# A change to a kernel

A Trainium2 kernel in Tile. Each change is traced through the code before it is run; then its result is given, and at the end why.

## The inputs

The reference program's inputs, by name, type and shape:

~~~text
x: float32 [4, 96, 64, 64]
L0_conv_ln_g: float32 [2, 96]
L0_conv_ln_b: float32 [2, 96]
L0_conv_in_w: float32 [2, 96, 384]
L0_conv_conv_w: float32 [2, 192, 4]
L0_conv_conv_b: float32 [2, 192]
L0_conv_xproj_w: float32 [2, 192, 38]
L0_conv_dt_w: float32 [2, 6, 192]
L0_conv_dt_b: float32 [2, 192]
L0_conv_A_log: float32 [2, 192, 16]
L0_conv_Dp: float32 [2, 192]
L0_conv_out_w: float32 [2, 192, 96]
L0_conv_gp_w: float32 [96, 96]
L0_conv_gp_b: float32 [96]
L0_conv_fus_w: float32 [96, 192]
L0_conv_fus_b: float32 [96]
L0_conv_bn_g: float32 [96]
L0_conv_bn_b: float32 [96]
L1_conv_in_w_a: float32 [192, 96]
L1_conv_conv_w_a: float32 [96, 1, 3, 3]
L1_conv_conv_b_a: float32 [96]
L1_conv_xproj_w_a: float32 [4, 22, 96]
L1_conv_dt_w_a: float32 [4, 96, 6]
L1_conv_dt_b_a: float32 [4, 96]
L1_conv_A_logs_a: float32 [384, 8]
L1_conv_Ds_a: float32 [384]
L1_conv_ln_g_a: float32 [96]
L1_conv_ln_b_a: float32 [96]
L1_conv_out_w_a: float32 [96, 96]
L1_conv_in_w_b: float32 [192, 96]
L1_conv_conv_w_b: float32 [96, 1, 3, 3]
L1_conv_conv_b_b: float32 [96]
L1_conv_xproj_w_b: float32 [4, 22, 96]
L1_conv_dt_w_b: float32 [4, 96, 6]
L1_conv_dt_b_b: float32 [4, 96]
L1_conv_A_logs_b: float32 [384, 8]
L1_conv_Ds_b: float32 [384]
L1_conv_ln_g_b: float32 [96]
L1_conv_ln_b_b: float32 [96]
L1_conv_out_w_b: float32 [96, 96]
L2_attn_w1: float32 [192, 96]
L2_attn_bn1_gamma: float32 [192]
L2_attn_bn1_beta: float32 [192]
L2_attn_bn1_mean: float32 [192]
L2_attn_bn1_var: float32 [192]
L2_attn_r: float32 [192, 192]
L2_attn_i: float32 [192, 192]
L2_attn_rb: float32 [192]
L2_attn_ib: float32 [192]
L2_attn_w2: float32 [96, 192]
L2_attn_bn2_gamma: float32 [96]
L2_attn_bn2_beta: float32 [96]
L2_attn_bn2_mean: float32 [96]
L2_attn_bn2_var: float32 [96]
L2_ffn_W1: float32 [384, 96]
L2_ffn_b1: float32 [384]
L2_ffn_W2: float32 [96, 384]
L2_ffn_b2: float32 [96]
L3_attn_Wqkv: float32 [96, 288]
L3_attn_bqkv: float32 [288]
L3_attn_Wff: float32 [96, 96]
L3_attn_bff: float32 [96]
L3_ffn_W1: float32 [384, 96]
L3_ffn_b1: float32 [384]
L3_ffn_W2: float32 [96, 384]
L3_ffn_b2: float32 [96]
~~~

## The kernel

This version passes the check below.

~~~python
from contextlib import ExitStack
import numpy as np
import concourse.bass as bass
import concourse.tile as tile
from concourse import mybir
from concourse._compat import with_exitstack
F32 = mybir.dt.float32
F16 = mybir.dt.float16
F8 = mybir.dt.float8e5
AF = mybir.ActivationFunctionType
ALU = mybir.AluOpType
PSUM = bass.MemoryType.PSUM
DRAM = bass.MemoryType.DRAM
NB, C, HW, L = 4, 96, 64, 4096
T, W = 1024, 512
NT, NW = L // T, L // W
DIN, NS0, RK = 192, 16, 6
NS1, NDIR = 8, 4
HID = 192
NF = 64
NHEAD, HD = 6, 16
FF = 384
EPS = 1e-5
def shape_constants():
    f = np.float32
    out = {}
    out["c_ident"] = np.eye(128, dtype=f)
    out["c_mean"] = np.full((C, 1), 1.0 / C, f)
    out["c_center"] = np.eye(C, dtype=f) - np.full((C, C), 1.0 / C, f)
    g = np.arange(C) // 3
    out["c_group"] = ((g[:, None] == g[None, :]) / 3.0).astype(f)
    hd = np.arange(C) // HD
    out["c_heads"] = ((hd[:, None] == hd[None, :]) * HD**-0.5).astype(f)
    p = np.arange(128)
    for name, n, ch in (("0", NS0, p % 8), ("1", NS1, p // NS1)):
        dl = 128 // n
        sel = np.zeros((C, C // dl, 128), f)
        for j in range(C // dl):
            sel[j * dl + ch, j, p] = 1.0
        out["c_sel" + name] = sel
        out["c_red" + name] = np.ascontiguousarray(sel.transpose(2, 1, 0))
    a = np.arange(NF, dtype=np.float64)
    th = 2 * np.pi * np.outer(a, a) / NF
    fwd = np.concatenate([np.cos(th), -np.sin(th)], 1) / NF
    out["c_fwd"] = np.concatenate([fwd, fwd], 0).astype(f)
    inv = np.block([[np.cos(th), -np.sin(th)], [-np.sin(th), -np.cos(th)]]) / NF
    out["c_inv"] = inv.astype(f)
    ph = 2 * np.pi * ((a[:, None, None] * (a[None, :, None] + NF * a[None, None, :])) % (NF * NF)) / (NF * NF)
    co, si = np.cos(ph), np.sin(ph)
    out["c_twid"] = np.concatenate(
        [np.concatenate([co, -si], 2), np.concatenate([si, co], 2)], 0
    ).astype(f)
    return out
V96 = {}
_n = 0
for _name, _k in (
    ("ln_g", 2), ("ln_b", 2), ("conv_b", 4), ("dt_b", 4), ("Dp", 4),
    ("gp_b", 1), ("fus_b", 1), ("bn_g", 1), ("bn_b", 1),
    ("s_conv_b", 2), ("s_dt_b", 8), ("s_Ds", 8), ("s_ln_g", 2), ("s_ln_b", 2),
    ("g1", 2), ("be1", 2), ("m1", 2), ("v1", 2), ("rd", 2), ("id", 2), ("rb", 2), ("ib", 2),
    ("g2", 1), ("be2", 1), ("m2", 1), ("v2", 1), ("fb2a", 1), ("fb2b", 1), ("bff", 1),
):
    V96[_name] = (_n, _k)
    _n += _k
NV96 = _n
def arrange(w):
    o = {}
    def cols(a):
        return np.asarray(a).reshape(-1, C).T
    def halves(a):
        return np.asarray(a).reshape(-1, 2, C).transpose(2, 0, 1).reshape(C, -1)
    v = {}
    p = "L0_conv_"
    v["ln_g"], v["ln_b"] = cols(w[p + "ln_g"]), cols(w[p + "ln_b"])
    v["conv_b"], v["dt_b"], v["Dp"] = halves(w[p + "conv_b"]), halves(w[p + "dt_b"]), halves(w[p + "Dp"])
    for n in ("gp_b", "fus_b", "bn_g", "bn_b"):
        v[n] = cols(w[p + n])
    q = "L1_conv_"
    s = ("_a", "_b")
    def both(n, f):
        return np.concatenate([f(w[q + n + x]) for x in s], 1)
    v["s_conv_b"] = both("conv_b", cols)
    v["s_dt_b"], v["s_Ds"] = both("dt_b", cols), both("Ds", cols)
    v["s_ln_g"], v["s_ln_b"] = both("ln_g", cols), both("ln_b", cols)
    r = "L2_attn_"
    for n, src in (("g1", "bn1_gamma"), ("be1", "bn1_beta"), ("m1", "bn1_mean"), ("v1", "bn1_var"),
                   ("rb", "rb"), ("ib", "ib")):
        v[n] = halves(w[r + src])
    v["rd"], v["id"] = halves(np.diagonal(w[r + "r"])), halves(np.diagonal(w[r + "i"]))
    for n, src in (("g2", "bn2_gamma"), ("be2", "bn2_beta"), ("m2", "bn2_mean"), ("v2", "bn2_var")):
        v[n] = cols(w[r + src])
    v["fb2a"], v["fb2b"] = cols(w["L2_ffn_b2"]), cols(w["L3_ffn_b2"])
    v["bff"] = cols(w["L3_attn_bff"])
    o["w_v96"] = np.concatenate([v[n] for n in V96], 1)
    o["w_in0"] = w[p + "in_w"].transpose(1, 0, 2)
    o["w_conv0"] = np.broadcast_to(w[p + "conv_w"].transpose(0, 2, 1)[None], (C + 1, 2, 4, DIN))
    o["w_bc0"] = w[p + "xproj_w"][:, :, RK:].reshape(2, 2, C, 2 * NS0).transpose(2, 0, 1, 3)
    o["w_xdt0"] = w[p + "xproj_w"][:, :, :RK].transpose(2, 0, 1)
    o["w_dt0"] = w[p + "dt_w"].transpose(1, 0, 2)
    o["w_alog0"] = w[p + "A_log"].reshape(2, DIN // 8, 8, NS0).transpose(3, 2, 0, 1).reshape(128, 2, DIN // 8)
    o["w_out0"] = w[p + "out_w"].reshape(2, 2, C, C).transpose(2, 0, 1, 3)
    o["w_gp"] = w[p + "gp_w"].T
    o["w_fus"] = w[p + "fus_w"].reshape(C, 2, C).transpose(2, 1, 0)
    o["w_in1"] = np.stack([w[q + "in_w" + x].T for x in s], 1)
    xq = np.stack([w[q + "xproj_w" + x] for x in s], 0)
    o["w_conv1"] = np.broadcast_to(
        np.stack([w[q + "conv_w" + x].reshape(C, 9).T for x in s], 0)[None], (C, 2, 9, C)
    )
    o["w_bc1"] = xq[:, :, RK:].transpose(3, 0, 1, 2)
    o["w_xdt1"] = xq[:, :, :RK].transpose(2, 0, 1, 3)
    o["w_dt1"] = np.stack([w[q + "dt_w" + x] for x in s], 0).transpose(3, 0, 1, 2)
    o["w_alog1"] = np.stack(
        [w[q + "A_logs" + x].reshape(NDIR, C * NS1 // 128, 128) for x in s], 0
    ).transpose(3, 0, 1, 2)
    o["w_out1"] = np.stack([w[q + "out_w" + x].T for x in s], 1)
    o["w_w1"] = w[r + "w1"].reshape(2, C, C).transpose(1, 0, 2)
    o["w_w2"] = w[r + "w2"].T.reshape(2, C, C).transpose(1, 0, 2)
    o["w_f1"] = np.stack([w[k + "W1"].T for k in ("L2_ffn_", "L3_ffn_")], 1)
    o["w_f2"] = np.stack([w[k + "W2"].T.reshape(3, 128, C) for k in ("L2_ffn_", "L3_ffn_")], 0).transpose(2, 0, 1, 3)
    o["w_fb1"] = np.stack([w[k + "b1"].reshape(3, 128) for k in ("L2_ffn_", "L3_ffn_")], 0).transpose(2, 0, 1)
    wq = np.concatenate([w["L3_attn_Wqkv"], w["L3_attn_bqkv"][None]], 0)
    o["w_q"] = wq[:, :C].T
    o["w_kv"] = wq[:, C:]
    o["w_ff"] = w["L3_attn_Wff"]
    return {n: np.ascontiguousarray(a) for n, a in o.items()}
class Common:
    def __init__(self, ctx, tc, w):
        nc = self.nc = tc.nc
        self.tc = tc
        self.w = w
        cp = self.cp = ctx.enter_context(tc.tile_pool(name="common", bufs=1))
        nc.scalar.preload_act_table_set("exp_and_others")
        self.v96 = self.load(cp, "w_v96")
        self.mean_w = self.load(cp, "c_mean")
        self.center_w = self.load(cp, "c_center")
        self.ident = self.load(cp, "c_ident")
        self.mhalf = cp.tile([128, T // 128], F32, name="mhalf")
        nc.vector.memset(self.mhalf, -0.5)
    def load(self, pool, name):
        src = self.w[name]
        t = pool.tile(list(src.shape), F32, name=name)
        self.nc.sync.dma_start(out=t, in_=src)
        return t
    def vec(self, name, i=0):
        at, n = V96[name]
        return self.v96[:, at + i:at + i + 1]
    def vecs(self, name):
        at, n = V96[name]
        return self.v96[:, at:at + n]
    def rsqrt(self, pool, src, eps, name):
        nc = self.nc
        p, n = src.shape
        ve = pool.tile([p, n], F32, tag=name + "_e", name=name + "_e")
        nc.vector.tensor_scalar(ve, src, eps, None, ALU.add)
        rs = pool.tile([p, n], F32, tag=name, name=name)
        nc.gpsimd.tensor_tensor(rs, ve, self.mhalf[:p, 0:n], ALU.pow)
        return rs
    def layer_norm(self, wk, ps, x, out):
        nc = self.nc
        width = x.shape[1]
        d = wk.tile([C, width], F32, tag="ln_d", name="ln_d", bufs=1)
        sq = wk.tile([C, width], F32, tag="ln_sq", name="ln_sq", bufs=1)
        n = width // 128
        vps = ps.tile([128, n], F32, tag="mm", name="ln_var")
        for at in range(0, width, W):
            cs = slice(at, at + W)
            mps = ps.tile([C, W], F32, tag="mm", name="ln_cent")
            nc.tensor.matmul(mps, self.center_w, x[:, cs], start=True, stop=True)
            nc.scalar.activation(sq[:, cs], mps, AF.Square)
            nc.scalar.copy(d[:, cs], mps)
            for j in range(at // 128, (at + W) // 128):
                nc.tensor.matmul(
                    vps[:, j:j + 1], sq[:, j * 128:(j + 1) * 128], self.mean_w, start=True, stop=True
                )
        rs = self.rsqrt(wk, vps, EPS, "ln_rs")
        for at in range(0, width, W):
            cs = slice(at, at + W)
            rps = ps.tile([C, W], F32, tag="mm", name="ln_rstd")
            for j in range(W // 128):
                q = at // 128 + j
                nc.tensor.matmul(
                    rps[:, j * 128:(j + 1) * 128], rs[:, q:q + 1].to_broadcast([128, C]), self.ident,
                    start=True, stop=True,
                )
            if out.dtype == F8:
                nc.vector.tensor_tensor(out[:, cs], d[:, cs], rps, ALU.mult, saturate=False)
            else:
                nc.vector.tensor_tensor(out[:, cs], d[:, cs], rps, ALU.mult)
class Scan:
    def __init__(self, k, wk, rep, ps, n_state, red, sel=None):
        self.k, self.nc = k, k.nc
        self.wk, self.rep, self.ps, self.red, self.sel = wk, rep, ps, red, sel
        self.ns, self.dl = n_state, 128 // n_state
        self.count = 0
    def spread_states(self, src):
        if self.ns == NS0:
            return bass.AP(src.tensor, src.offset, [(T, self.ns), (0, self.dl), (1, T)])
        return bass.AP(src.tensor, src.offset, [(0, self.dl), (T, self.ns), (1, T)])
    def spread_channels(self, src, j):
        at = src.offset + j * self.dl * T
        if self.ns == NS0:
            return bass.AP(src.tensor, at, [(0, self.ns), (T, self.dl), (1, T)])
        return bass.AP(src.tensor, at, [(T, self.dl), (0, self.ns), (1, T)])
    def states(self, dram):
        bc = self.wk.tile([128, 2, T], F32, tag="bc", name="bc")
        for m in range(2):
            self.nc.sync.dma_start(out=bc[:, m, :], in_=self.spread_states(dram[m * self.ns:(m + 1) * self.ns, :]))
        return bc
    def chunk(self, j, acol, delta, du_dram, delta_dram, bc, init, keep, yps, first, last, rev):
        nc = self.nc
        da = self.rep.tile([128, T], F32, tag="sc_a", name="sc_a")
        for at in range(0, T, W):
            cs = slice(at, at + W)
            dps = self.ps.tile([128, W], F32, tag="rep", name="rep_d", bufs=3)
            nc.tensor.matmul(dps, self.sel[:, j, :], delta[:, cs], start=True, stop=True)
            nc.scalar.activation(da[:, cs], dps, AF.Exp, scale=acol)
        h = self.rep.tile([128, T], F32, tag="sc_h", name="sc_h")
        nc.sync.dma_start(out=h, in_=self.spread_channels(du_dram, j))
        on = nc.gpsimd if self.count % 3 == 0 else nc.vector
        self.count += 1
        on.tensor_tensor(h, h, bc[:, 0, :], ALU.mult)
        if rev:
            nc.vector.tensor_tensor_scan(h[:, ::-1], da[:, ::-1], h[:, ::-1], init, ALU.mult, ALU.add)
        else:
            nc.vector.tensor_tensor_scan(h, da, h, init, ALU.mult, ALU.add)
        if keep is not None:
            nc.scalar.copy(keep, h[:, 0:1] if rev else h[:, T - 1:T])
        nc.gpsimd.tensor_tensor(h, h, bc[:, 1, :], ALU.mult)
        for at in range(0, T, W):
            cs = slice(at, at + W)
            nc.tensor.matmul(yps[:, cs], self.red[:, j, :], h[:, cs], start=first, stop=last)
@with_exitstack
def stage_mamba(ctx: ExitStack, k: Common, x: bass.AP, mid: bass.AP, bn: bass.AP):
    nc, tc = k.nc, k.tc
    wp = ctx.enter_context(tc.tile_pool(name="m_w", bufs=1))
    wk = ctx.enter_context(tc.tile_pool(name="m_wk", bufs=2))
    rep = ctx.enter_context(tc.tile_pool(name="m_rep", bufs=4))
    dr = ctx.enter_context(tc.tile_pool(name="m_dr", bufs=3, space=DRAM))
    ps = ctx.enter_context(tc.tile_pool(name="m_ps", bufs=3, space=PSUM))
    NCH = C // 8
    bc_w = k.load(wp, "w_bc0")
    xdt = k.load(wp, "w_xdt0")
    dt_w = k.load(wp, "w_dt0")
    acol = k.load(wp, "w_alog0")
    out_w = k.load(wp, "w_out0")
    gp_w = k.load(wp, "w_gp")
    fus_w = k.load(wp, "w_fus")
    red = k.load(wp, "c_red0")
    sc = Scan(k, wk, rep, ps, NS0, red, k.load(wp, "c_sel0"))
    nc.scalar.activation(acol, acol, AF.Exp)
    nc.vector.tensor_scalar(acol, acol, -1.0, None, ALU.mult)
    wdt = wp.tile([C, 2, 2, DIN], F32, name="wdt0")
    conv_w = wp.tile([C + 1, 2, 4, DIN], F32, name="conv_w0")
    z_w = wp.tile([C + 1, 2, DIN], F32, name="z_w0")
    dp_w = wp.tile([C, 2, 2, C], F32, name="dp_w0")
    with tc.tile_pool(name="m_ld", bufs=1) as ld:
        in_w = k.load(ld, "w_in0")
        taps = k.load(ld, "w_conv0")
        gl = ld.tile([C, C + 1], F32, name="gl")
        for i in range(2):
            for q in range(2):
                pw = ps.tile([C, DIN], F32, tag="mm", name="wdt_ps")
                nc.tensor.matmul(pw, xdt[:, i, q * C:(q + 1) * C], dt_w[:, i, :], start=True, stop=True)
                nc.vector.tensor_copy(wdt[:, i, q, :], pw)
                nc.vector.tensor_scalar(dp_w[:, i, q, :], k.ident[:C, :C], k.vec("Dp", i * 2 + q), None, ALU.mult)
            nc.vector.tensor_scalar(gl[:, 0:C], k.ident[:C, :C], k.vec("ln_g", i), None, ALU.mult)
            nc.vector.tensor_copy(gl[:, C:C + 1], k.vec("ln_b", i))
            pw = ps.tile([C + 1, 2 * DIN], F32, tag="mm", name="in_ps")
            nc.tensor.matmul(pw, gl, in_w[:, i, :], start=True, stop=True)
            for tap in range(4):
                nc.vector.tensor_tensor(conv_w[:, i, tap, :], pw[:, 0:DIN], taps[:, i, tap, :], ALU.mult)
            nc.vector.tensor_copy(z_w[:, i, :], pw[:, DIN:2 * DIN])
    stats = wp.tile([C, NB * L // W, 6], F32, name="bn_stats")
    hns = []
    for i in range(2):
        hn = wp.tile([C + 1, T + 3], F32, name="hn%d" % i)
        nc.vector.memset(hn[C:C + 1, :], 1.0)
        hns.append(hn)
    def before(i, t, s, hn, hn_prev):
        if t == 0:
            nc.vector.memset(hn[:, 0:3], 0.0)
        else:
            nc.vector.tensor_copy(hn[:, 0:3], hn_prev[:, T:T + 3])
        k.layer_norm(wk, ps, s, hn[0:C, 3:3 + T])
        xc = wk.tile([C, 2, T], F32, tag="xc", name="xc")
        sz = wk.tile([C, 2, T], F32, tag="sz", name="sz")
        delta = wk.tile([C, 2, T], F32, tag="delta", name="delta")
        bcs = wk.tile([2 * NS0, T], F32, tag="bcs", name="bcs")
        for q in range(2):
            for at in range(0, T, W):
                pz = ps.tile([C, W], F32, tag="mm", name="xc_ps")
                for tap in range(4):
                    nc.tensor.matmul(
                        pz, conv_w[:, i, tap, q * C:(q + 1) * C], hn[:, at + tap:at + tap + W],
                        start=tap == 0, stop=tap == 3,
                    )
                nc.scalar.activation(xc[:, q, at:at + W], pz, AF.Silu, bias=k.vec("conv_b", i * 2 + q))
        for q in range(2):
            for at in range(0, T, W):
                pz = ps.tile([C, W], F32, tag="mm", name="z_ps")
                nc.tensor.matmul(
                    pz, z_w[:, i, q * C:(q + 1) * C], hn[:, 3 + at:3 + at + W], start=True, stop=True
                )
                nc.scalar.activation(sz[:, q, at:at + W], pz, AF.Silu)
        for at in range(0, T, W):
            pb = ps.tile([2 * NS0, W], F32, tag="mm", name="bc_ps")
            for kk in range(2):
                nc.tensor.matmul(pb, bc_w[:, i, kk, :], xc[:, kk, at:at + W], start=kk == 0, stop=kk == 1)
            nc.scalar.copy(bcs[:, at:at + W], pb)
        bcd = dr.tile([2 * NS0, T], F32, tag="bcd", name="bcd")
        nc.sync.dma_start(out=bcd, in_=bcs)
        dds = []
        for q in range(2):
            for at in range(0, T, W):
                pd = ps.tile([C, W], F32, tag="mm", name="dt_ps")
                for kk in range(2):
                    nc.tensor.matmul(
                        pd, wdt[:, i, kk, q * C:(q + 1) * C], xc[:, kk, at:at + W], start=kk == 0, stop=kk == 1
                    )
                nc.scalar.activation(delta[:, q, at:at + W], pd, AF.Softplus, bias=k.vec("dt_b", i * 2 + q))
            du = wk.tile([C, T], F32, tag="du", name="du")
            nc.gpsimd.tensor_tensor(du, delta[:, q, :], xc[:, q, :], ALU.mult)
            dd = None
            ud = dr.tile([C, T], F32, tag="ud%d" % q, name="ud")
            nc.sync.dma_start(out=ud, in_=du)
            dds.append((dd, ud))
        return xc, sz, delta, dds, sc.states(bcd)
    def scans(i, t, ready, carry_prev, carry):
        xc, sz, delta, dds, bc = ready
        ys = []
        for q in range(2):
            yps = ps.tile([C, T], F32, tag="y", name="y_ps", bufs=1)
            for at in range(0, T, W):
                nc.tensor.matmul(yps[:, at:at + W], dp_w[:, i, q, :], xc[:, q, at:at + W], start=True, stop=False)
            for j in range(NCH):
                c = q * NCH + j
                sc.chunk(
                    j, acol[:, i, c:c + 1], delta[:, q, :], dds[q][1], dds[q][0], bc,
                    0.0 if t == 0 else carry_prev[:, c:c + 1],
                    None if t == NT - 1 else carry[:, c:c + 1], yps, False, j == NCH - 1, False,
                )
            y = wk.tile([C, T], F32, tag="yg%d" % q, name="yg", bufs=1)
            nc.vector.tensor_tensor(y, yps, sz[:, q, :], ALU.mult)
            ys.append(y)
        return ys
    def after(b, i, t, s, ys, gterm):
        for at in range(0, T, W):
            cs = slice(at, at + W)
            po = ps.tile([C, W], F32, tag="mm", name="out_ps")
            for q in range(2):
                nc.tensor.matmul(po, out_w[:, i, q, :], ys[q][:, cs], start=q == 0, stop=q == 1)
            nc.vector.tensor_tensor(s[:, cs], s[:, cs], po, ALU.add)
        if i == 1:
            for at in range(0, T, W):
                cs = slice(at, at + W)
                pf = ps.tile([C, W], F32, tag="mm", name="fus_ps")
                nc.tensor.matmul(pf, fus_w[:, 0, :], s[:, cs], start=True, stop=True)
                o = wk.tile([C, W], F32, tag="fused", name="fused")
                nc.scalar.activation(o, pf, AF.Identity, bias=gterm)
                nc.vector.bn_stats(stats[:, (b * L + t * T + at) // W, :], o)
                nc.sync.dma_start(out=mid[b, :, t * T + at:t * T + at + W], in_=o)
    def load_part(b, t):
        s = wk.tile([C, T], F32, tag="seq", name="seq", bufs=6)
        nc.sync.dma_start(out=s, in_=x[b, :, t * T:(t + 1) * T])
        if t == 0:
            images[b] = [[], wk.tile([C, L // W, 6], F32, tag="gp_st", name="gp_st"), None]
        parts, st, _ = images[b]
        parts.append(s)
        for r in range(T // W):
            nc.vector.bn_stats(st[:, t * (T // W) + r, :], s[:, r * W:(r + 1) * W])
        if t < NT - 1:
            return
        mv = wk.tile([C, 2], F32, tag="gp_mv", name="gp_mv")
        nc.vector.bn_aggr(mv, st.rearrange("p a b -> p (a b)"))
        gps = ps.tile([C, 1], F32, tag="mm", name="gp_ps")
        nc.tensor.matmul(gps, gp_w, mv[:, 0:1], start=True, stop=True)
        gp = wk.tile([C, 1], F32, tag="gp", name="gp")
        nc.scalar.activation(gp, gps, AF.Relu, bias=k.vec("gp_b"))
        gps2 = ps.tile([C, 1], F32, tag="mm", name="gp_ps2")
        nc.tensor.matmul(gps2, fus_w[:, 1, :], gp, start=True, stop=True)
        gterm = wk.tile([C, 1], F32, tag="gterm", name="gterm")
        nc.vector.tensor_tensor(gterm, gps2, k.vec("fus_b"), ALU.add)
        images[b][2] = gterm
    turns = [(b, i, t) for b in range(NB) for i in range(2) for t in range(NT)]
    images = {}
    def prepare(n):
        b, i, t = turns[n]
        if i == 0:
            load_part(b, t)
        return before(i, t, images[b][0][t], hns[n % 2], hns[(n + 1) % 2])
    ready = prepare(0)
    carry_prev = None
    for n, (b, i, t) in enumerate(turns):
        soon = prepare(n + 1) if n + 1 < len(turns) else None
        carry = wk.tile([128, 2 * NCH], F32, tag="carry", name="carry")
        ys = scans(i, t, ready, carry_prev, carry)
        after(b, i, t, images[b][0][t], ys, images[b][2])
        ready, carry_prev = soon, carry
    mv = wp.tile([C, 2], F32, name="bn_mv")
    nc.vector.bn_aggr(mv, stats.rearrange("p a b -> p (a b)"))
    rs = k.rsqrt(wp, mv[:, 1:2], EPS, "bn_rs")
    nc.vector.tensor_tensor(bn[:, 0:1], rs, k.vec("bn_g"), ALU.mult)
    sm = wp.tile([C, 1], F32, name="bn_sm")
    nc.vector.tensor_tensor(sm, mv[:, 0:1], bn[:, 0:1], ALU.mult)
    nc.vector.tensor_tensor(bn[:, 1:2], k.vec("bn_b"), sm, ALU.subtract)
@with_exitstack
def stage_ss2d(ctx: ExitStack, k: Common, x: bass.AP, mid: bass.AP, bn: bass.AP, mid2: bass.AP):
    nc, tc = k.nc, k.tc
    wp = ctx.enter_context(tc.tile_pool(name="s_w", bufs=1))
    big = ctx.enter_context(tc.tile_pool(name="s_big", bufs=1))
    wk = ctx.enter_context(tc.tile_pool(name="s_wk", bufs=2))
    rep = ctx.enter_context(tc.tile_pool(name="s_rep", bufs=4))
    dr = ctx.enter_context(tc.tile_pool(name="s_dr", bufs=3, space=DRAM))
    ps = ctx.enter_context(tc.tile_pool(name="s_ps", bufs=3, space=PSUM))
    NCH = C // 16
    PW = HW + 2
    in_w = k.load(wp, "w_in1")
    conv_w = k.load(wp, "w_conv1")
    bc_w = k.load(wp, "w_bc1")
    xdt = k.load(wp, "w_xdt1")
    dt_w = k.load(wp, "w_dt1")
    acol = k.load(wp, "w_alog1")
    out_w = k.load(wp, "w_out1")
    group = k.load(wp, "c_group")
    red = k.load(wp, "c_red1")
    sc = Scan(k, wk, rep, ps, NS1, red, k.load(wp, "c_sel1"))
    nc.scalar.activation(acol, acol, AF.Exp)
    nc.vector.tensor_scalar(acol, acol, -1.0, None, ALU.mult)
    wdt = wp.tile([C, 2, NDIR, C], F32, name="wdt1")
    dsum = wp.tile([C, 2], F32, name="dsum")
    for i in range(2):
        for tap in range(9):
            nc.vector.tensor_tensor(conv_w[:, i, tap, :], conv_w[:, i, tap, :], in_w[:, i, 0:C], ALU.mult)
        for d in range(NDIR):
            pw = ps.tile([C, C], F32, tag="mm", name="wdt_ps")
            nc.tensor.matmul(pw, xdt[:, i, d, :], dt_w[:, i, d, :], start=True, stop=True)
            nc.vector.tensor_copy(wdt[:, i, d, :], pw)
        nc.vector.tensor_reduce(dsum[:, i:i + 1], k.vecs("s_Ds")[:, i * 4:i * 4 + 4], mybir.AxisListType.X, ALU.add)
    xp = wp.tile([C, PW, PW], F32, name="xp")
    nc.gpsimd.memset(xp, 0.0)
    def rows(r, n):
        return xp[:, 1 + r:1 + r + n, 1:1 + HW]
    def before(i, d, t, src):
        delta = wk.tile([C, T], F32, tag="delta", name="delta")
        bcs = wk.tile([2 * NS1, T], F32, tag="bcs", name="bcs")
        for at in range(0, T, W):
            cs = slice(t * T + at, t * T + at + W)
            pb = ps.tile([2 * NS1, W], F32, tag="mm", name="bc_ps")
            nc.tensor.matmul(pb, bc_w[:, i, d, :], src[:, cs], start=True, stop=True)
            nc.scalar.copy(bcs[:, at:at + W], pb)
        bcd = dr.tile([2 * NS1, T], F32, tag="bcd", name="bcd")
        nc.sync.dma_start(out=bcd, in_=bcs)
        for at in range(0, T, W):
            cs = slice(t * T + at, t * T + at + W)
            pd = ps.tile([C, W], F32, tag="mm", name="dt_ps")
            nc.tensor.matmul(pd, wdt[:, i, d, :], src[:, cs], start=True, stop=True)
            nc.scalar.activation(delta[:, at:at + W], pd, AF.Softplus, bias=k.vec("s_dt_b", i * 4 + d))
        du = wk.tile([C, T], F32, tag="du", name="du")
        nc.gpsimd.tensor_tensor(du, delta, src[:, t * T:(t + 1) * T], ALU.mult)
        dd = None
        ud = dr.tile([C, T], F32, tag="ud", name="ud")
        nc.sync.dma_start(out=ud, in_=du)
        return delta, dd, ud, sc.states(bcd)
    for b in range(NB):
        x0 = big.tile([C, L], F32, tag="x0", name="x0")
        st = wk.tile([C, L // W, 6], F32, tag="gn_st", name="gn_st")
        for t in range(L // W):
            cs = slice(t * W, (t + 1) * W)
            nc.sync.dma_start(out=x0[:, cs], in_=mid[b, :, cs])
            xr = wk.tile([C, W], F32, tag="xr", name="xr")
            nc.sync.dma_start(out=xr, in_=x[b, :, cs])
            nc.scalar.activation(x0[:, cs], x0[:, cs], AF.Identity, scale=bn[:, 0:1], bias=bn[:, 1:2])
            nc.gpsimd.tensor_tensor(x0[:, cs], x0[:, cs], xr, ALU.add)
            nc.vector.bn_stats(st[:, t, :], x0[:, cs])
        mv = wk.tile([C, 2], F32, tag="gn_mv", name="gn_mv")
        nc.vector.bn_aggr(mv, st.rearrange("p a b -> p (a b)"))
        gm_ps = ps.tile([C, 1], F32, tag="mm", name="gm_ps")
        nc.tensor.matmul(gm_ps, group, mv[:, 0:1], start=True, stop=True)
        gm = wk.tile([C, 1], F32, tag="gm", name="gm")
        nc.vector.tensor_copy(gm, gm_ps)
        dm = wk.tile([C, 1], F32, tag="dm", name="dm")
        nc.vector.tensor_tensor(dm, mv[:, 0:1], gm, ALU.subtract)
        gq = wk.tile([C, 1], F32, tag="gq", name="gq")
        nc.vector.scalar_tensor_tensor(gq, dm, dm, mv[:, 1:2], ALU.mult, ALU.add)
        gv_ps = ps.tile([C, 1], F32, tag="mm", name="gv_ps")
        nc.tensor.matmul(gv_ps, group, gq, start=True, stop=True)
        grs = k.rsqrt(wk, gv_ps, EPS, "gn_rs")
        for r in range(0, HW, 8):
            nc.vector.tensor_scalar(
                rows(r, 8), x0[:, r * HW:(r + 8) * HW].rearrange("p (h w) -> p h w", w=HW), gm, grs,
                ALU.subtract, ALU.mult,
            )
        for i in range(2):
            xc = big.tile([C, L], F32, tag="xc", name="xc")
            sz = big.tile([C, L], F32, tag="sz", name="sz")
            for r in range(0, HW, 8):
                pa = ps.tile([C, W], F32, tag="mm", name="xc_ps")
                for tap in range(9):
                    nc.tensor.matmul(
                        pa, conv_w[:, i, tap, :], xp[:, r + tap // 3:r + tap // 3 + 8, tap % 3:tap % 3 + HW],
                        start=tap == 0, stop=tap == 8,
                    )
                nc.scalar.activation(xc[:, r * HW:(r + 8) * HW], pa, AF.Silu, bias=k.vec("s_conv_b", i))
            for r in range(0, HW, 8):
                pz = ps.tile([C, W], F32, tag="mm", name="z_ps")
                nc.tensor.matmul(pz, in_w[:, i, C:2 * C], rows(r, 8), start=True, stop=True)
                nc.scalar.activation(sz[:, r * HW:(r + 8) * HW], pz, AF.Silu)
            xct = big.tile([C, L], F32, tag="xct", name="xct")
            nc.scalar.copy(xct.rearrange("p (w h) -> p w h", h=HW), xc.rearrange("p (h w) -> p w h", w=HW))
            ysum = big.tile([C, L], F32, tag="ysum", name="ysum")
            nc.vector.tensor_scalar(ysum, xc, dsum[:, i:i + 1], None, ALU.mult)
            turns = [(d, NT - 1 - n if d >= 2 else n, n) for d in (0, 2, 1, 3) for n in range(NT)]
            def prepare(n):
                d, t, _ = turns[n]
                return before(i, d, t, xct if d % 2 else xc)
            ready = prepare(0)
            carry_prev = None
            for n, (d, t, step) in enumerate(turns):
                soon = prepare(n + 1) if n + 1 < len(turns) else None
                delta, dd, ud, bc = ready
                carry = wk.tile([128, NCH], F32, tag="carry", name="carry")
                yps = ps.tile([C, T], F32, tag="y", name="y_ps", bufs=1)
                for j in range(NCH):
                    sc.chunk(
                        j, acol[:, i, d, j:j + 1], delta, ud, dd, bc,
                        0.0 if step == 0 else carry_prev[:, j:j + 1],
                        None if step == NT - 1 else carry[:, j:j + 1], yps, j == 0, j == NCH - 1, d >= 2,
                    )
                if d % 2:
                    n_w = T // HW
                    view = ysum.rearrange("p (h w) -> p w h", w=HW)[:, n_w * t:n_w * (t + 1), :]
                    nc.vector.tensor_tensor(view, view, yps.rearrange("p (w h) -> p w h", h=HW), ALU.add)
                else:
                    cs = slice(t * T, (t + 1) * T)
                    nc.vector.tensor_tensor(ysum[:, cs], ysum[:, cs], yps, ALU.add)
                ready, carry_prev = soon, carry
            for t in range(L // W):
                cs = slice(t * W, (t + 1) * W)
                yn = wk.tile([C, W], F32, tag="yn", name="yn")
                k.layer_norm(wk, ps, ysum[:, cs], yn)
                nc.scalar.activation(yn, yn, AF.Identity, scale=k.vec("s_ln_g", i), bias=k.vec("s_ln_b", i))
                nc.gpsimd.tensor_tensor(yn, yn, sz[:, cs], ALU.mult)
                po = ps.tile([C, W], F32, tag="mm", name="out_ps")
                nc.tensor.matmul(po, out_w[:, i, :], yn, start=True, stop=True)
                if i == 0:
                    nc.scalar.copy(rows(8 * t, 8), po.rearrange("p (h w) -> p h w", w=HW))
                else:
                    nc.vector.tensor_tensor(x0[:, cs], x0[:, cs], po, ALU.add)
                    nc.sync.dma_start(out=mid2[b, :, cs], in_=x0[:, cs])
@with_exitstack
def stage_tokens(ctx: ExitStack, k: Common, mid2: bass.AP, out: bass.AP):
    nc, tc = k.nc, k.tc
    wp = ctx.enter_context(tc.tile_pool(name="t_w", bufs=1))
    big = ctx.enter_context(tc.tile_pool(name="t_big", bufs=1))
    wk = ctx.enter_context(tc.tile_pool(name="t_wk", bufs=2))
    ps = ctx.enter_context(tc.tile_pool(name="t_ps", bufs=3, space=PSUM))
    fwd = k.load(wp, "c_fwd")
    inv = k.load(wp, "c_inv")
    w2 = k.load(wp, "w_w2")
    heads = k.load(wp, "c_heads")
    w_q = k.load(wp, "w_q")
    w_kv = k.load(wp, "w_kv")
    w_ff = k.load(wp, "w_ff")
    s1 = k.rsqrt(wp, k.vecs("v1"), EPS, "bn1_rs")
    nc.vector.tensor_tensor(s1, s1, k.vecs("g1"), ALU.mult)
    w1n = wp.tile([C, 2, C + 1], F32, name="w1n")
    nc.sync.dma_start(out=w1n[:, :, 0:C], in_=k.w["w_w1"])
    sm = wp.tile([C, 2], F32, name="bn1_sm")
    nc.vector.tensor_tensor(sm, k.vecs("m1"), s1, ALU.mult)
    nc.vector.tensor_tensor(w1n[:, :, C], k.vecs("be1"), sm, ALU.subtract)
    w1t = wp.tile([C + 1, HID], F32, name="w1t")
    for q in range(2):
        nc.vector.tensor_scalar(w1n[:, q, 0:C], w1n[:, q, 0:C], s1[:, q:q + 1], None, ALU.mult)
        pt = ps.tile([C + 1, C], F32, tag="mm", name="w1_ps")
        nc.tensor.matmul(pt, w1n[:, q, :], k.ident[:C, :C], start=True, stop=True)
        nc.vector.tensor_copy(w1t[:, q * C:(q + 1) * C], pt)
    s2 = k.rsqrt(wp, k.vec("v2"), EPS, "bn2_rs")
    nc.vector.tensor_tensor(s2, s2, k.vec("g2"), ALU.mult)
    b2 = wp.tile([C, 1], F32, name="bn2_b")
    nc.vector.tensor_tensor(b2, k.vec("m2"), s2, ALU.mult)
    nc.vector.tensor_tensor(b2, k.vec("be2"), b2, ALU.subtract)
    nid = wp.tile([C, 2], F32, name="nid")
    nc.vector.tensor_scalar(nid, k.vecs("id"), -1.0, None, ALU.mult)
    f1 = wp.tile([C, 2, FF], F8, name="f1")
    f2 = wp.tile([128, 2, 3, C], F8, name="f2")
    fb1 = wp.tile([128, 2, 3], F32, name="fb1")
    fb2 = wp.tile([C, 2], F32, name="fb2")
    with tc.tile_pool(name="t_ld", bufs=1) as ld:
        nc.scalar.activation(f1, k.load(ld, "w_f1"), AF.Copy, saturate=False)
        nc.scalar.activation(f2, k.load(ld, "w_f2"), AF.Copy, saturate=False)
        fb1q = ld.tile([128, 2, 3], F8, name="fb1q")
        nc.vector.tensor_copy(fb1q, k.load(ld, "w_fb1"), saturate=False)
        nc.vector.tensor_copy(fb1, fb1q)
        fb2q = ld.tile([C, 2], F8, name="fb2q")
        for i, n in enumerate(("fb2a", "fb2b")):
            nc.vector.tensor_copy(fb2q[:, i:i + 1], k.vec(n), saturate=False)
        nc.vector.tensor_copy(fb2, fb2q)
    twid = wp.tile([128, NF, 128], F32, name="c_twid")
    for g in range(4):
        nc.sync.dma_start(out=twid[:, g * 16:(g + 1) * 16, :], in_=k.w["c_twid"][:, g * 16:(g + 1) * 16, :])
    def spectral(t):
        xl = big.tile([C + 1, L], F32, tag="xl", name="xl")
        nc.gpsimd.memset(xl[C:C + 1, :], 1.0)
        for r in range(NW):
            cs = slice(r * W, (r + 1) * W)
            k.layer_norm(wk, ps, t[:, cs], xl[0:C, cs])
        xv = xl.rearrange("p (a n) -> p n a", n=NF)
        h = big.tile([128, C, NF], F32, tag="hz", name="h")
        for g in range(NF // 4):
            ph = ps.tile([128, 4, C], F32, tag="fa", name="h_ps")
            for j in range(4):
                for q in range(2):
                    nc.tensor.matmul(
                        ph[q * 64:(q + 1) * 64, j, :], xv[:, g * 4 + j, :], w1t[:, q * C:(q + 1) * C],
                        start=True, stop=True,
                    )
            nc.scalar.activation(h.rearrange("p c n -> p n c")[:, g * 4:(g + 1) * 4, :], ph, AF.Relu)
        fa = []
        for q in range(2):
            a = big.tile([128, C, NF], F32, tag="fa", name="fa", bufs=2)
            fa.append(a)
            for g in range(C // 8):
                pa = ps.tile([128, 8, NF], F32, tag="fa", name="fa_ps")
                for j in range(8):
                    for ri in range(2):
                        nc.tensor.matmul(
                            pa[ri * 64:(ri + 1) * 64, j, :], h[q * 64:(q + 1) * 64, g * 8 + j, :],
                            fwd[q * 64:(q + 1) * 64, ri * 64:(ri + 1) * 64], start=True, stop=True,
                        )
                if g % 2:
                    nc.scalar.copy(a[:, g * 8:(g + 1) * 8, :], pa)
                else:
                    nc.vector.tensor_copy(a[:, g * 8:(g + 1) * 8, :], pa)
        zw = big.tile([128, C, NF], F32, tag="hz", name="zw")
        for g in range(NF // 4):
            zs = []
            for q in range(2):
                px = ps.tile([C, 4, 128], F32, tag="fb", name="x_ps", bufs=2)
                for j in range(4):
                    nc.tensor.matmul(
                        px[:, j, :], fa[q][:, :, g * 4 + j], twid[:, g * 4 + j, :], start=True, stop=True
                    )
                u = wk.tile([C, 4, 128], F32, tag="u", name="u")
                nc.scalar.activation(
                    u[:, :, 0:64], px[:, :, 64:128], AF.Identity, scale=nid[:, q:q + 1], bias=k.vec("rb", q)
                )
                nc.scalar.activation(
                    u[:, :, 64:128], px[:, :, 0:64], AF.Identity, scale=k.vec("id", q), bias=k.vec("ib", q)
                )
                z = wk.tile([C, 4, 128], F32, tag="z%d" % q, name="z")
                nc.vector.scalar_tensor_tensor(z, px, k.vec("rd", q), u, ALU.mult, ALU.add)
                nc.vector.tensor_scalar(z, z, 0.0, None, ALU.max)
                zs.append(z)
            pw = ps.tile([128, 4, C], F32, tag="fb", name="zw_ps", bufs=2)
            for j in range(4):
                for q in range(2):
                    nc.tensor.matmul(pw[:, j, :], zs[q][:, j, :], w2[:, q, :], start=q == 0, stop=q == 1)
            nc.scalar.copy(zw.rearrange("p c n -> p n c")[:, g * 4:(g + 1) * 4, :], pw)
        bz = big.tile([128, C, NF], F32, tag="fa", name="bz", bufs=2)
        for g in range(C // 8):
            pb = ps.tile([128, 8, NF], F32, tag="fa", name="bz_ps")
            for j in range(8):
                for ri in range(2):
                    nc.tensor.matmul(
                        pb[ri * 64:(ri + 1) * 64, j, :], zw[:, g * 8 + j, :], inv[:, ri * 64:(ri + 1) * 64],
                        start=True, stop=True,
                    )
            if g % 2:
                nc.scalar.copy(bz[:, g * 8:(g + 1) * 8, :], pb)
            else:
                nc.vector.tensor_copy(bz[:, g * 8:(g + 1) * 8, :], pb)
        tv = t.rearrange("p (a n) -> p n a", n=NF)
        for g in range(NF // 8):
            po = ps.tile([C, 8, NF], F32, tag="fa", name="o_ps")
            for j in range(8):
                nc.tensor.matmul(
                    po[:, j, :], bz[:, :, g * 8 + j], twid[:, g * 8 + j, 0:64], start=True, stop=True
                )
            o = wk.tile([C, 8, NF], F32, tag="o", name="o")
            nc.scalar.activation(o, po, AF.Identity, scale=s2, bias=b2)
            view = tv[:, g * 8:(g + 1) * 8, :]
            nc.vector.tensor_tensor(view, view, o, ALU.add)
    def ffn(t, i, dst):
        for r in range(NW):
            cs = slice(r * W, (r + 1) * W)
            xq = wk.tile([C, W], F8, tag="xq", name="xq")
            k.layer_norm(wk, ps, t[:, cs], xq)
            hq = wk.tile([128, 3, W], F8, tag="hq", name="hq")
            for j in range(3):
                pf = ps.tile([128, W], F32, tag="mm", name="f1_ps")
                nc.tensor.matmul(pf, f1[:, i, j * 128:(j + 1) * 128], xq, start=True, stop=True)
                y = wk.tile([128, W], F16, tag="fy", name="fy")
                nc.scalar.copy(y, pf)
                nc.vector.tensor_scalar(y, y, fb1[:, i, j:j + 1], 0.0, ALU.add, ALU.max)
                nc.gpsimd.tensor_copy(hq[:, j, :], y, saturate=False)
            po = ps.tile([C, W], F32, tag="mm", name="f2_ps")
            for j in range(3):
                nc.tensor.matmul(po, f2[:, i, j, :], hq[:, j, :], start=j == 0, stop=j == 2)
            o = wk.tile([C, W], F16, tag="fo", name="fo")
            nc.scalar.copy(o, po)
            nc.vector.tensor_scalar(o, o, fb2[:, i:i + 1], None, ALU.add)
            nc.gpsimd.tensor_tensor(t[:, cs], t[:, cs], o, ALU.add)
            if dst is not None:
                nc.sync.dma_start(out=dst[:, cs], in_=t[:, cs])
    def attention(t):
        xl = big.tile([C + 1, L], F32, tag="xl", name="xl")
        nc.gpsimd.memset(xl[C:C + 1, :], 1.0)
        psv = ps.tile([C, C], F32, tag="fb", name="vk_ps", bufs=2)
        for r in range(NW):
            cs = slice(r * W, (r + 1) * W)
            k.layer_norm(wk, ps, t[:, cs], xl[0:C, cs])
            for g in range(2):
                pk = ps.tile([128, 2, 2 * C], F32, tag="fa", name="kv_ps")
                for j in range(2):
                    at = r * W + (g * 2 + j) * 128
                    nc.tensor.matmul(pk[:, j, :], xl[:, at:at + 128], w_kv, start=True, stop=True)
                kv = wk.tile([128, 2, 2 * C], F32, tag="kv", name="kv")
                if g:
                    nc.scalar.copy(kv, pk)
                else:
                    nc.vector.tensor_copy(kv, pk)
                for j in range(2):
                    n = (r * 2 + g) * 2 + j
                    nc.tensor.matmul(
                        psv, kv[:, j, C:2 * C], kv[:, j, 0:C], start=n == 0, stop=n == L // 128 - 1
                    )
        vk = wk.tile([C, C], F32, tag="vk", name="vk")
        nc.vector.tensor_tensor(vk, psv, heads, ALU.mult)
        pm = ps.tile([C, C], F32, tag="mm", name="m_ps")
        nc.tensor.matmul(pm, vk, w_ff, start=True, stop=True)
        m = wk.tile([C, C], F32, tag="m", name="m")
        nc.vector.tensor_copy(m, pm)
        pq = ps.tile([C + 1, C], F32, tag="mm", name="qm_ps")
        nc.tensor.matmul(pq, w_q, m, start=True, stop=True)
        qm = wk.tile([C + 1, C], F32, tag="qm", name="qm")
        nc.vector.tensor_copy(qm, pq)
        for r in range(NW):
            cs = slice(r * W, (r + 1) * W)
            po = ps.tile([C, W], F32, tag="mm", name="at_ps")
            nc.tensor.matmul(po, qm, xl[:, cs], start=True, stop=True)
            nc.vector.scalar_tensor_tensor(t[:, cs], po, k.vec("bff"), t[:, cs], ALU.add, ALU.add)
    for b in range(NB):
        t = big.tile([C, L], F32, tag="t", name="t", bufs=2)
        for r in range(4):
            nc.sync.dma_start(out=t[:, r * 1024:(r + 1) * 1024], in_=mid2[b, :, r * 1024:(r + 1) * 1024])
        spectral(t)
        ffn(t, 0, None)
        attention(t)
        ffn(t, 1, out[b])
@with_exitstack
def kernel_body(ctx: ExitStack, tc: tile.TileContext, x: bass.AP, w: dict, out: bass.AP):
    k = Common(ctx, tc, w)
    dp = ctx.enter_context(tc.tile_pool(name="mids", bufs=1, space=DRAM))
    mid = dp.tile([NB, C, L], F32, name="mid")
    mid2 = dp.tile([NB, C, L], F32, name="mid2")
    bn = k.cp.tile([C, 2], F32, name="bn_scale")
    stage_mamba(k, x, mid, bn)
    stage_ss2d(k, x, mid, bn, mid2)
    stage_tokens(k, mid2, out)
def kernel(**inputs):
    import concourse.bacc as _bacc
    from concourse.bass_utils import run_bass_kernel_spmd as _run
    nc = _bacc.Bacc("TRN2", target_bir_lowering=False, num_devices=1)
    given = {n: np.asarray(a) for n, a in inputs.items()}
    arrays = {"x": np.ascontiguousarray(given.pop("x")).reshape(NB, C, L)}
    arrays.update(arrange(given))
    arrays.update(shape_constants())
    arrays = {f"in_{n}_dram": a for n, a in arrays.items()}
    aps = {
        n[3:-5]: nc.dram_tensor(n, a.shape, mybir.dt.from_np(a.dtype), kind="ExternalInput").ap()
        for n, a in arrays.items()
    }
    out = nc.dram_tensor("out_0_dram", (NB, C, L), F32, kind="ExternalOutput").ap()
    with tile.TileContext(nc) as tc:
        kernel_body(tc, aps.pop("x"), aps, out)
    r = _run(nc, [arrays], core_ids=[0])
    return r.results[0]["out_0_dram"].reshape(NB, C, HW, HW)
~~~

## The check

Each version is built for the chip and then run in the instruction-level simulator with its race detector on. The run must end, and the outputs must be finite and agree with the reference within bounds. A version can fail by a data race, a semaphore race, a deadlock, NaN or inf, wrong values, a read of memory that it has not written, or a refusal by the build. The simulator fills memory that was never written with NaN and refuses most reads of bytes that still belong to an earlier tile. Tile gives a tile its slot at its first write; tiles of one tag take their slots in the order in which the code first writes them, while other ready work may be reordered; a deadlock over slots is found when the kernel is built.

## Change 1, to the kernel above

~~~diff
--- before.py
+++ after.py
@@ -212,7 +212,8 @@
         for at in range(0, T, W):
             cs = slice(at, at + W)
             dps = self.ps.tile([128, W], F32, tag="rep", name="rep_d", bufs=3)
-            nc.tensor.matmul(dps, self.sel[:, j, :], delta[:, cs], start=True, stop=True)
+            g = j * self.dl // 32 * 32
+            nc.tensor.matmul(dps, self.sel[g:g + 32, j, :], delta[g:g + 32, cs], start=True, stop=True)
             nc.scalar.activation(da[:, cs], dps, AF.Exp, scale=acol)
         h = self.rep.tile([128, T], F32, tag="sc_h", name="sc_h")
         nc.sync.dma_start(out=h, in_=self.spread_channels(du_dram, j))
@@ -226,9 +227,13 @@
         if keep is not None:
             nc.scalar.copy(keep, h[:, 0:1] if rev else h[:, T - 1:T])
         nc.gpsimd.tensor_tensor(h, h, bc[:, 1, :], ALU.mult)
+        g = j * self.dl // 32 * 32
+        first = first and j * self.dl % 32 == 0
         for at in range(0, T, W):
             cs = slice(at, at + W)
-            nc.tensor.matmul(yps[:, cs], self.red[:, j, :], h[:, cs], start=first, stop=last)
+            nc.tensor.matmul(
+                yps[g:g + 32, cs], self.red[:, j, g:g + 32], h[:, cs], start=first, stop=last, skip_group_check=True
+            )
 @with_exitstack
 def stage_mamba(ctx: ExitStack, k: Common, x: bass.AP, mid: bass.AP, bn: bass.AP):
     nc, tc = k.nc, k.tc
@@ -331,7 +336,10 @@
         for q in range(2):
             yps = ps.tile([C, T], F32, tag="y", name="y_ps", bufs=1)
             for at in range(0, T, W):
-                nc.tensor.matmul(yps[:, at:at + W], dp_w[:, i, q, :], xc[:, q, at:at + W], start=True, stop=False)
+                nc.tensor.matmul(
+                    yps[:, at:at + W], dp_w[:, i, q, :], xc[:, q, at:at + W], start=True, stop=False,
+                    skip_group_check=True,
+                )
             for j in range(NCH):
                 c = q * NCH + j
                 sc.chunk(
~~~

### Trace

Step 1. The hunks, in order.
- Hunk 1, `Scan.chunk`, selector matmul: the contraction shrinks from 96 partitions to 32, from `g = j * self.dl // 32 * 32`. It touches `self.sel`, `delta` and `dps` (tag "rep", 3 slots of one bank each).
- Hunk 2, `Scan.chunk`, reduction matmul: the output shrinks to `yps[g:g + 32, cs]`, the weights to `self.red[:, j, g:g + 32]`, `first` is redefined, and `skip_group_check=True` is added. It touches `yps` (tag "y", 1 slot, [96, 1024] fp32 = 4096 bytes = 2 banks).
- Hunk 3, `stage_mamba.scans`: only `skip_group_check=True` on the `dp_w` matmul. The call in `stage_ss2d` is not touched.

Step 2. Does the 32-row window hold every nonzero row of the selector? The constant is `sel[j * dl + ch, j, p] = 1.0`. For stage_mamba, `n_state` is 16, so dl = 8 and j runs 0..11.
- j = 0: rows 0..7, g = 0.
- j = 3: rows 24..31, g = 0.
- j = 4: rows 32..39, g = 32.
- j = 7: rows 56..63, g = 32.
- j = 11: rows 88..95, g = 64.

For stage_ss2d, dl = 16 and j runs 0..5: rows 0..15 and 16..31 give g = 0, rows 32..63 give g = 32, rows 64..95 give g = 64. The rows left out are zero in every case, so `dps` has the same values. `delta` is [96, T], and 64 + 32 = 96 stays inside it.

Step 3. Are these operands legal? Weights `[32, 128]` and moving `[32, 512]` both start at partition 0, 32 or 64, which are row tile positions. The output is `[128, 512]` fp32, exactly one bank. In `scans`, `delta[:, q, :]` is passed as a view, and slicing its partitions again gives the same q half. `sel` and `red` are loaded whole by `k.load` before use.

Step 4. Can two row tiles write one bank at once? The Trainium skill's PSUM page says that TensorE writes from different row tiles into one bank × quadrant collide. Row tiles change between j = 3 and j = 4 in mamba, and between j = 1 and j = 2 in ss2d. Each `dps` is a fresh tile among three slots, and each is read by `nc.scalar.activation(da[:, cs], dps, AF.Exp, scale=acol)`. A slot is reused only after that read, which itself follows the earlier matmul's completion. The `yps` matmuls all contract from partition 0 with K = 128 (96 for `dp_w`), so they share one row tile position and differ only in column tile. No collision appears here.

Step 5. Does the reduction write the right outputs? `red` is the selector transposed to [128, C // dl, C]. Its nonzero columns for j are j*dl .. j*dl + dl - 1, inside g..g+31. The slice is [128, 32], the output starts at partition g, and 0, 32 and 64 are valid column tile positions. Columns outside the window contributed zeros before, so additions are lost nowhere. What those zeros did do, however, was put the first matmul's write on all 96 partitions. That leaves the question of who starts each quadrant.

Step 6. Who starts the quadrants in mamba? `scans` first issues `dp_w[:, i, q, :]` with `start=True` on `yps[:, at:at + W]`, 96 partitions and 512 columns, once per bank. Quadrants 0, 1 and 2 are cleared, written, and their bits set. The chunks then get `first = False`, so `False and ...` is False and all 12 of them accumulate. j = 0 adds to quadrant 0, j = 4 to quadrant 1, j = 11 to quadrant 2. The stage's values are unchanged. The stop flag comes only at j = 11 on quadrant 2, and stop has no effect on hardware; the group check is skipped on all these matmuls. How the checker treats an unstopped skipped group is not in the printed lines.

Step 7. Who starts them in ss2d? The call passes `j == 0, j == NCH - 1, d >= 2` and no `dp_w` matmul precedes it. Tracing `first = first and j * self.dl % 32 == 0`:
- j = 0: True and 0 % 32 == 0, so start=True with g = 0. Only partitions 0..31 are written.
- j = 1: False. It accumulates on quadrant 0, correctly.
- j = 2: the incoming `first` is False, so start=False, although this is the first write of this `yps` to partitions 32..63.
- j = 3: start=False, quadrant 1.
- j = 4: start=False, although this is the first write to partitions 64..95.
- j = 5: start=False, stop=True.

The remainder test can only turn True into False, so it never supplies the missing starts.

Step 8. Does the start at j = 0 clear quadrants 1 and 2 as a side effect? By the PSUM page, the zero region is the 2 KiB bank times the 32-partition quadrants that the matmul writes. With M = 32 at partition 0, that is quadrant 0 alone. The bits of quadrants 1 and 2 stay as earlier matmuls left them.

Step 9. What did earlier matmuls leave? s_ps needs 3 banks for "mm", 3 for "rep" and 2 for "y", all 8 banks, as m_ps did. Every bank was therefore written by mamba matmuls, and the mamba tiles of width 512 set bits over whole columns. At the first ss2d turn, j = 2 adds onto mamba leftovers wherever bits are set. At turn 2 the tag "y" has one slot, so the same two banks hold turn 1's finished sums for partitions 32..95 with their bits set. j = 2 and j = 4 then add onto those sums. Turn 16 of a half contains the sum of all preceding turns in those partitions. Nothing between turns clears them; the vector read `nc.vector.tensor_tensor(ysum[:, cs], ysum[:, cs], yps, ALU.add)` does not touch the bits.

Step 10. What form does the failure take? The leftovers are finite, written by ordinary matmuls. `ysum` partitions 32..95 are wrong by whole scan outputs, `layer_norm` over channels spreads the error to all 96, and `mid2` carries it to the output. The layer norm bounds the magnitude, so NaN is unlikely. A checker that counted an accumulating matmul as a read of an older tile's bytes would name it a stale read instead; the vector reads themselves touch bytes that this tile has just written.

Step 11. Weighing. The selector window, the row tiles and the mamba accumulation hold. The missing start on quadrants 1 and 2 in stage_ss2d occurs on every schedule, from the first turn of the first image. Finite wrong values are forecast, with a stale-read report as the second possibility. A pass would need a start that clears all partitions of the bank, against the skill's zero region.

Verdict before the run: it gives wrong values (chance of passing: 8 in 100).

### Result

The version read memory that it had not written, or went out of bounds.

~~~text
RuntimeError: Attempt to read data for psum tensor y_ps_16353 (id: 2353) accessed memory that's potentially conflicting with
  - y_ps_15819 (line 337, id: 2290)
~~~

## Trying a fix

Step 7 found the missing starts at j = 2 and j = 4. The accumulating matmul on y_ps_16353, likely the first `stage_ss2d` accumulator, reads bytes of y_ps_15819, allocated at line 337 in `scans`: step 10's stale read. Each quadrant's first chunk must start it.

~~~diff
--- before.py
+++ after.py
@@ -533,5 +533,5 @@
                         j, acol[:, i, d, j:j + 1], delta, ud, dd, bc,
                         0.0 if step == 0 else carry_prev[:, j:j + 1],
-                        None if step == NT - 1 else carry[:, j:j + 1], yps, j == 0, j == NCH - 1, d >= 2,
+                        None if step == NT - 1 else carry[:, j:j + 1], yps, True, j == NCH - 1, d >= 2,
                     )
                 if d % 2:
~~~

With `True` passed, the remainder test starts j = 0, 2 and 4, while j = 1, 3 and 5 accumulate. Each quadrant is thus overwritten before anything adds to it, in both banks. A later start cannot spoil an earlier quadrant, which is already complete. `stage_mamba` still passes False. Space and tile counts stay the same. The remaining risk is the stop flag, set on quadrant 2 alone, should a later check object to it. Chance of passing: 88 in 100.

The patched version passed the check.

The pass confirms that the missing starts were the fault. The patched version, not run on a chip, cures it without adding any order: j = 0, 2 and 4 each start one quadrant. The 32-row windows and outputs are kept, and no overlap is given up. The stops stay on quadrant 2 alone, and the check raised no objection to that. The `scans` call needs no mending, since `dp_w` starts its quadrants.

## Why change 1 failed

By the Trainium skill's PSUM page, a start clears written-bits only in the quadrants it writes, and a later matmul without a start adds where bits are set. Before the change the j = 0 matmul wrote all 96 partitions, so one start per bank covered all three quadrants. A chip would be harmed (not run): old sums would enter partitions 32..95.

The trace in hindsight. Steps 7 to 9 reached the cause. Step 10 ranked the outcomes wrongly: it called the stale-read report something that would follow if a checker "counted an accumulating matmul as a read of an older tile's bytes", and step 11 put finite wrong values first. The check itself says it "refuses most reads of bytes that still belong to an earlier tile". `start=False` over set bits must read those bytes to add to them, so the refusal comes before any output is compared.

Step 6 left open how unstopped quadrants would be treated. The patched version still stops quadrant 2 alone, in both stages, and it passed.

To carry over. When a matmul's output is narrowed to 32-partition quadrants, check in every caller that a start covers each quadrant of each bank before anything accumulates there; one wider matmul may cover several, as `dp_w` does. A missing start over set bits adds to the earlier tile's bytes, and this simulator refuses that read before any values are compared.
